# A change to a kernel

A Trainium2 kernel in Tile for eight cores. Each change is traced through the code before it is run; then its result is given, and at the end why.

## The inputs

From the reference program:

~~~python
kernel_name = 'mk_sandwich_d1_jaxref_r4_a225a8'
_drawn_inputs = setup_float32
def setup_float32(seed: int=0):
    np.random.seed(seed)
    _w = jnp.asarray
    def _L0_attn_setup():
        import jax, jax.numpy as jnp
        import numpy as np
        import math
        B, N, D, H = (8, 1024, 256, 16)
        DH = D // H
        key = jax.random.key(0)
        k1, k2, k3, k4 = jax.random.split(key, 4)
        s = 1.0 / math.sqrt(D)
        return {'x': jax.random.normal(k1, (B, N, D), dtype=jnp.float32), 'Wqk': jax.random.normal(k2, (D, D), dtype=jnp.float32) * s, 'Wv': jax.random.normal(k3, (D, D), dtype=jnp.float32) * s, 'Wo': jax.random.normal(k4, (D, D), dtype=jnp.float32) * s, 'tau': jnp.ones((H, 1, 1), dtype=jnp.float32)}
    _L0_attn_in = _L0_attn_setup()
    def _L0_ffn_setup():
        import jax, jax.numpy as jnp
        import numpy as np
        import math
        D_MODEL = 256
        D_FF = 1024
        NUM_EXPERTS = 8
        NUM_SHARED = 1
        E_ROUTED = NUM_EXPERTS - NUM_SHARED
        TOP_K = 2
        CAP_FACTOR = 1.25
        B, S = (4, 512)
        T = B * S
        CAPACITY = math.ceil(CAP_FACTOR * T * TOP_K / E_ROUTED)
        SHARED_SCALE = 1.0
        def _layernorm(x, g, b, eps=1e-05):
            mu = jnp.mean(x, axis=-1, keepdims=True)
            var = jnp.mean((x - mu) ** 2, axis=-1, keepdims=True)
            return (x - mu) * jax.lax.rsqrt(var + eps) * g + b
        key = jax.random.key(0)
        ks = jax.random.split(key, 10)
        s = 0.02
        return {'x': jax.random.normal(ks[0], (B, S, D_MODEL), dtype=jnp.float32), 'ln_g': jnp.ones((D_MODEL,), jnp.float32), 'ln_b': jnp.zeros((D_MODEL,), jnp.float32), 'Wr': jax.random.normal(ks[1], (D_MODEL, E_ROUTED), jnp.float32) * s, 'W1': jax.random.normal(ks[2], (E_ROUTED, D_MODEL, D_FF), jnp.float32) * s, 'W3': jax.random.normal(ks[3], (E_ROUTED, D_MODEL, D_FF), jnp.float32) * s, 'W2': jax.random.normal(ks[4], (E_ROUTED, D_FF, D_MODEL), jnp.float32) * s, 'W1s': jax.random.normal(ks[5], (D_MODEL, D_FF), jnp.float32) * s, 'W3s': jax.random.normal(ks[6], (D_MODEL, D_FF), jnp.float32) * s, 'W2s': jax.random.normal(ks[7], (D_FF, D_MODEL), jnp.float32) * s}
    _L0_ffn_in = _L0_ffn_setup()
    _d = {'L0_attn_x': _L0_attn_in['x'], 'L0_attn_Wqk': _L0_attn_in['Wqk'], 'L0_attn_Wv': _L0_attn_in['Wv'], 'L0_attn_Wo': _L0_attn_in['Wo'], 'L0_attn_tau': _L0_attn_in['tau'], 'L0_ffn_ln_g': _L0_ffn_in['ln_g'], 'L0_ffn_ln_b': _L0_ffn_in['ln_b'], 'L0_ffn_Wr': _L0_ffn_in['Wr'], 'L0_ffn_W1': _L0_ffn_in['W1'], 'L0_ffn_W3': _L0_ffn_in['W3'], 'L0_ffn_W2': _L0_ffn_in['W2'], 'L0_ffn_W1s': _L0_ffn_in['W1s'], 'L0_ffn_W3s': _L0_ffn_in['W3s'], 'L0_ffn_W2s': _L0_ffn_in['W2s']}
    _x0 = _d['L0_attn_x']
    _d['L0_attn_x'] = jax.random.normal(jax.random.fold_in(jax.random.key(0), 1), (4, 2048, 256), dtype=_x0.dtype)
    del _x0
    return _d
def setup_float32(seed=0):
    import zlib
    import numpy as np
    out = dict(_drawn_inputs(seed))
    spreads = {'L0_attn_tau': (1.0, 0.2), 'L0_ffn_ln_g': (1.0, 0.2), 'L0_ffn_ln_b': (0.0, 0.1)}
    factors = {}
    for name, (base, spread) in spreads.items():
        noise = np.random.default_rng([zlib.crc32(name.encode()), seed]).standard_normal(out[name].shape)
        drawn = base * np.exp(spread * noise) if base else spread * noise
        out[name] = jnp.asarray(drawn.astype(out[name].dtype))
    for name, factor in factors.items():
        out[name] = (out[name] * factor).astype(out[name].dtype)
    return out
def setup_inputs():
    return {k: jnp.asarray(v).astype(jnp.bfloat16) for k, v in setup_float32(0).items()}
~~~

## The kernel

This version passes the check below.

~~~python
import math
import numpy as np
import ml_dtypes
from concourse import mybir, bass
from concourse.libnrt import PhysicalAddress, get_dma_mask_from_physical, logical_to_physical_core_id
from concourse.kernels.custom_comms.operand import DstId, remote_transfer
BF = mybir.dt.bfloat16
F32 = mybir.dt.float32
ALU = mybir.AluOpType
ACT = mybir.ActivationFunctionType
AX = mybir.AxisListType
ENG = mybir.EngineType
NT = 8
E = 7
CAP = 732
EPS = 1e-5
ROW = 264
BIG = 16384
NONE = 8192
SLOTS = 128
PRE = 4
C2 = NT * E
def input_shard_spec():
    return {}
def _consts():
    bf = ml_dtypes.bfloat16
    I = np.eye(128, dtype=np.float32)
    J = np.ones((128, 128), np.float32)
    p = np.arange(128)
    tri = np.triu(J, 1)
    W = np.zeros((8, 128, 8, 128), np.float32)
    for pid in range(8):
        for r in range(8):
            W[pid, :, r] = tri - J + (I if r < pid else 0.0)
    cb = np.concatenate([I, -J / 256, I - J / 256, -J / 256, tri, J, p[:, None] // 16 == p[None, :] // 16, -BIG * I, tri - J + 1025 * I, -8 * J], axis=1).astype(bf)
    same = 0.5 * (p[:, None] // 16 == p[None, :] // 16).astype(np.float32)
    mask8 = (p[:, None] // 16 == np.arange(8)[None, :]).astype(np.float32)
    d16 = (p[:, None] % 16 == np.arange(16)[None, :]).astype(np.float32)
    rank = np.broadcast_to(np.arange(E, 0, -1, dtype=np.float32), (128, E))
    eps = np.broadcast_to(np.array([EPS, EPS * EPS, -0.5, -0.5], np.float32), (128, 4))
    cf = np.concatenate([same, mask8, d16, rank, eps, p[:, None] + 1.0], axis=1).astype(np.float32)
    return W.astype(bf).reshape(8, 128, 1024), cb, cf
def kernel(tc, ins, outs):
    nc = tc.nc
    V, G, A_, PE = nc.vector, nc.gpsimd, nc.scalar, nc.tensor
    x = ins["L0_attn_x"]
    out = outs[0]
    Wd, cbd, cfd = _consts()
    Wd = nc.inline_tensor(Wd, name="prefix_w")
    cbd = nc.inline_tensor(cbd, name="const_bf")
    cfd = nc.inline_tensor(cfd, name="const_f")
    A_.preload_act_table_set("natural_log_exp_and_others")
    pid = nc.sync.partition_id()
    xv = x.rearrange("b n d -> (b n) d").rearrange("(j p r) d -> p j (r d)", p=128, r=8)
    outv = out.rearrange("b n d -> (b n) d").rearrange("(j p r) d -> j p r d", p=128, r=8)
    def after(inst, prev):
        if prev is not None:
            tc.add_manual_dep(inst.ins, prev.ins.name, mybir.DependencyInfo(mybir.DependencyClass.Sync, mybir.DependencyReason.DATA), reason="order")
    with tc.sbuf_pool(name="const", bufs=1) as cp, tc.sbuf_pool(name="rot", bufs=2) as rot, tc.psum_pool(name="ps", bufs=7) as pp, tc.psum_pool(name="pw", bufs=1) as pw:
        def T(shape, dt, name):
            return cp.tile(shape, dt, name=name)
        def PS(shape, dt=F32):
            n = 1
            for s in shape[1:]:
                n *= s
            t = pp.tile([128, 512 if dt == F32 else 1024], dt, name="ps" if dt == F32 else "psb", tag="ps", uniquify=True)
            v = t[:, 0:n]
            if len(shape) == 3:
                v = v.rearrange("p (a b) -> p a b", a=shape[1])
            elif len(shape) == 4:
                v = v.rearrange("p (a b c) -> p a b c", a=shape[1], b=shape[2])
            return v
        wp_cm = tc.sbuf_pool(name="wexp", bufs=4)
        wp = wp_cm.__enter__()
        fr_cm = tc.sbuf_pool(name="front", bufs=1)
        fr = fr_cm.__enter__()
        def F(shape, dt, name):
            return fr.tile(shape, dt, name=name)
        xt = T([128, NT, 256], BF, "xt")
        for g in range(4):
            nc.sync.dma_start(out=xt[:, 2 * g:2 * g + 2, :], in_=xv[:, 2 * g:2 * g + 2, bass.ds(pid * 256, 256)])
        cb = T([128, 1280], BF, "cb")
        A_.dma_start(out=cb[:], in_=cbd.ap())
        ident, _, _, _, _, ones, same16, nbig, low, n8 = (cb[:, i * 128:(i + 1) * 128] for i in range(10))
        cen = [cb[:, 256:512], cb[:, 128:384]]
        def wload(eng, ap, k, name, pool=None):
            t = (pool or cp).tile([128, k, ap.shape[-1]], BF, name=name)
            return t, eng.dma_start(out=t[:], in_=ap.rearrange("(k p) f -> p k f", p=128))
        wqk, _ = wload(A_, ins["L0_attn_Wqk"], 2, "wqk", fr)
        cf = T([128, 164], F32, "cf")
        A_.dma_start(out=cf[:], in_=cfd.ap())
        same = cf[:, 0:128]
        nh2 = cf[:, 161:163]
        slot1 = cf[:, 163:164]
        mask8 = cf[:, 128:136]
        d16 = cf[:, 136:152]
        tier = cf[:, 152:159]
        eps1 = cf[:, 159:160]
        eps2 = cf[:, 160:161]
        wv, _ = wload(A_, ins["L0_attn_Wv"], 2, "wv", fr)
        wo, _ = wload(A_, ins["L0_attn_Wo"], 2, "wo", fr)
        wr, _ = wload(A_, ins["L0_ffn_Wr"], 2, "wr")
        taub = T([128, 2], BF, "taub")
        tau = ins["L0_attn_tau"]
        for blk in range(2):
            G.dma_start(out=taub[:, blk:blk + 1], in_=bass.AP(tau, 8 * blk, [[1, 8], [0, 16], [1, 1]]))
        gbb = T([128, 2, 2], BF, "gbb")
        G.dma_start(out=gbb[:, 0, :], in_=ins["L0_ffn_ln_g"].rearrange("(k p) -> p k", p=128))
        G.dma_start(out=gbb[:, 1, :], in_=ins["L0_ffn_ln_b"].rearrange("(k p) -> p k", p=128))
        bB = T([128, 2, 128], BF, "bB")
        G.tensor_copy(bB[:], gbb[:, 1, :, None].to_broadcast([128, 2, 128]))
        wpre = T([128, 1024], BF, "wpre")
        nc.sync.dma_start(out=wpre[:], in_=Wd.ap()[bass.ds(pid, 1)].rearrange("o p f -> (o p) f"))
        hhx = T([128, NT, ROW], BF, "hhx")
        hh = hhx[:, :, 0:256]
        w1s, _ = wload(nc.sync, ins["L0_ffn_W1s"], 2, "w1s")
        w3s, ld = wload(nc.sync, ins["L0_ffn_W3s"], 2, "w3s")
        w2s, ld2 = wload(nc.sync, ins["L0_ffn_W2s"], 8, "w2s")
        x1 = T([128, NT, 256], F32, "x1")
        hT = T([128, 2, 1024], BF, "hT")
        oh = T([128, E, 2, NT], BF, "oh")
        lg = T([128, NT, E], F32, "lg")
        allh = T([128, 8, 2 * C2], BF, "allh")
        D = F([128, 8, 16], F32, "D")
        allD = F([128, 8, 128], F32, "allD")
        tauf = T([128, 2], F32, "tauf")
        G.tensor_scalar(tauf[:], taub[:], 2.0 / math.sqrt(2048.0), None, ALU.mult)
        mtau = T([128, 2, 8], F32, "mtau")
        G.tensor_tensor(mtau[:], mask8[:, None, :].to_broadcast([128, 2, 8]), tauf[:, :, None].to_broadcast([128, 2, 8]), ALU.mult)
        gbf = T([128, 2, 2], F32, "gbf")
        xT = F([128, 2, 1024], BF, "xT")
        qk = F([128, NT, 256], BF, "qk")
        vT = F([128, 2, 1024], BF, "vT")
        st = T([128, NT, 6], F32, "st")
        mv = T([128, NT, 2], F32, "mv")
        rs = T([128, NT], F32, "rs")
        epv = T([128, NT], F32, "epv")
        def stats(g):
            for j in (2 * g, 2 * g + 1):
                V.bn_stats(st[:, j, :], xt[:, j, :])
                V.bn_aggr(mv[:, j, :], st[:, j, :])
        def rstd(h):
            s = slice(4 * h, 4 * h + 4)
            A_.activation(rs[:, s], mv[:, s, 1], ACT.Ln, bias=eps1)
            A_.activation(rs[:, s], rs[:, s], ACT.Exp, scale=-0.5)
        def xpose(g):
            tp = PS([128, 2, 2, 128], BF)
            for j in range(2):
                for k in range(2):
                    PE.transpose(tp[:, k, j, :], xt[:, 2 * g + j, k * 128:(k + 1) * 128], ident)
            A_.copy(xT[:, :, g * 256:(g + 1) * 256].rearrange("p k (j t) -> p k j t", j=2), tp)
        def centre(w, name, eng):
            wc = F([128, 2, 256], BF, name)
            ps = PS([128, 2, 256])
            for m in range(2):
                for k in range(2):
                    PE.matmul(ps[:, m, :], cen[k][:, m * 128:(m + 1) * 128], w[:, k, :], start=(k == 0), stop=(k == 1))
            eng(wc[:], ps)
            return wc
        def qproj(g):
            for j in (2 * g, 2 * g + 1):
                q = PS([128, 256])
                for k in range(2):
                    PE.matmul(q, xT[:, k, j * 128:(j + 1) * 128], wqc[:, k, :], start=(k == 0), stop=(k == 1))
                if j in (1, 3):
                    V.tensor_scalar(qk[:, j, :], q, rs[:, j:j + 1], None, ALU.mult)
                else:
                    A_.activation(qk[:, j, :], q, ACT.Copy, scale=rs[:, j:j + 1])
        prs = {}
        def gram(g):
            dt = PS([128, 2, 128])
            for blk in range(2):
                for t in range(2):
                    c = qk[:, 2 * g + t, blk * 128:(blk + 1) * 128]
                    PE.matmul(dt[:, blk, :], c, c, start=(t == 0), stop=(t == 1))
            prs[g] = rot.tile([128, 2, 8, 16], F32, name="prod")
            V.tensor_tensor(prs[g][:], dt.rearrange("p b (h e) -> p b h e", h=8),
                            mtau[:, :, :, None].to_broadcast([128, 2, 8, 16]), ALU.mult)
        def gred(g):
            V.tensor_reduce(D[:, 2 * g:2 * g + 2, :], prs[g][:].rearrange("p b h e -> p b e h"), AX.X, ALU.add)
        def warm(n):
            for _ in range(n):
                PE.matmul(wps[:], wz[:, 0:128], wz[:], start=True, stop=True)
        def xc(j):
            V.tensor_scalar(x1[:, j, :], xt[:, j, :], mv[:, j, 0:1], None, ALU.subtract)
        ms = tc.manual_schedule(engines={ENG.PE, ENG.Activation, ENG.DVE, ENG.Pool})
        ms.__enter__()
        wz = T([128, 512], BF, "wz")
        wps = pw.tile([128, 512], F32, name="wps")
        V.memset(wz[:], 0.0)
        warm(6)
        xr = T([128, E, ROW], BF, "xr")
        shw = T([128, NT, 256], BF, "shw")
        msk = T([128, E, 2 * NT], F32, "msk")
        msk2 = T([128, E, NT], F32, "msk2")
        for m in (msk, msk2):
            G.memset(m[:], 1.0)
            G.memset(m[:, :, 0:1], 0.0)
        G.memset(hhx[:, :, 256 + E:ROW], 0.0)
        G.memset(shw[:], 0.0)
        G.memset(xr[:], 0.0)
        tki = T([128, 1024], mybir.dt.int32, "tki")
        G.iota(tki[:], pattern=[[1, 1024]], base=-NONE, channel_multiplier=0)
        tok = T([128, 1024], F32, "tok")
        G.tensor_copy(tok[:], tki[:])
        slot = T([128, 1024], BF, "slot")
        G.tensor_copy(slot[:], slot1.to_broadcast([128, 1024]))
        wqc = centre(wqk, "wqc", A_.copy)
        for g in range(4):
            stats(g)
        xpose(0)
        xpose(1)
        rstd(0)
        xpose(2)
        qproj(0)
        xpose(3)
        rstd(1)
        qproj(1)
        gram(0)
        qproj(2)
        gram(1)
        gred(0)
        qproj(3)
        gram(2)
        gred(1)
        gram(3)
        gred(2)
        gred(3)
        G.tensor_scalar(gbf[:, 0], gbb[:, 0], (1.0 + EPS) ** -0.5, None, ALU.mult)
        G.tensor_copy(gbf[:, 1], gbb[:, 1])
        gwr = T([128, 2, E], F32, "gwr")
        for k in range(2):
            G.tensor_scalar(gwr[:, k, :], wr[:, k, :], gbf[:, 0, k:k + 1], None, ALU.mult)
        def split(src, name, n, psum=True):
            t = F([128, 2, 2, n], BF, name)
            if psum:
                f = F([128, 2, n], F32, name + "_f")
                A_.copy(f[:], src)
                src = f[:]
            G.tensor_copy(t[:, 0], src)
            G.tensor_tensor(t[:, 1], src, t[:, 0], ALU.subtract)
            return t
        gws = split(gwr[:], "gws", E, False)
        G.tensor_scalar(epv[:], mv[:, :, 1], EPS, EPS * EPS, ALU.mult, ALU.add)
        vxe = T([128, NT], F32, "vxe")
        G.tensor_scalar(vxe[:], mv[:, :, 1], EPS * EPS / (1.0 + EPS), None, ALU.add)
        with tc.collective(replica_groups=[list(range(8))], shared_outs=[allD[:]], sems=1) as cc:
            (recv,) = cc.sems
            cc.remote_dma_broadcast_einops(allD[:], D[:].rearrange("p a e -> p (a e)"), remote_sem=recv, repeat="R p f -> S p R f")
            for j in range(NT):
                xc(j)
            wvc = centre(wv, "wvc", A_.copy)
            woT = F([128, 2, 256], BF, "woT")
            tp = PS([128, 2, 256], BF)
            for dk in range(2):
                for ck in range(2):
                    PE.transpose(tp[:, dk, ck * 128:(ck + 1) * 128], wo[:, ck, dk * 128:(dk + 1) * 128], ident)
            A_.copy(woT[:], tp)
            ps = PS([128, 2, E])
            for m in range(2):
                for i in range(4):
                    PE.matmul(ps[:, m, :], cen[i % 2][:, m * 128:(m + 1) * 128], gws[:, i // 2, i % 2, :], start=(i == 0), stop=(i == 3))
            wrc = split(ps, "wrc", E)
            for n in range(2):
                for m in range(2):
                    vp = PS([128, 512])
                    for k in range(2):
                        PE.matmul(vp, wvc[:, k, m * 128:(m + 1) * 128], xT[:, k, n * 512:(n + 1) * 512], start=(k == 0), stop=(k == 1))
                    A_.copy(vT[:, m, n * 512:(n + 1) * 512], vp)
            ps = PS([128, 2, E])
            for ck in range(2):
                for i in range(4):
                    PE.matmul(ps[:, ck, :], woT[:, i % 2, ck * 128:(ck + 1) * 128], wrc[:, i // 2, i % 2, :], start=(i == 0), stop=(i == 3))
            Z = split(ps, "Z", E)
            woc = F([128, 2, 256], BF, "woc")
            ps = PS([128, 2, 256])
            for ck in range(2):
                for k in range(2):
                    PE.matmul(ps[:, ck, :], woT[:, k, ck * 128:(ck + 1) * 128], cen[k], start=(k == 0), stop=(k == 1))
            A_.copy(woc[:], ps)
            ps = PS([128, 2, 256])
            for ck in range(2):
                for k in range(2):
                    PE.matmul(ps[:, ck, :], wv[:, k, ck * 128:(ck + 1) * 128], cen[k], start=(k == 0), stop=(k == 1))
            cc.wait_inc(recv, 16, acquire=[allD[:]])
        dot = F([128, 8, 16], F32, "dot")
        red = V.tensor_reduce(dot[:].rearrange("p a e -> p (a e)"), allD[:].rearrange("p r f -> p f r"), AX.X, ALU.add)
        wvs = split(ps, "wvs", 256)
        w1, w3, w2 = [], [], []
        hist = [red, red]
        def wexp(e):
            for lst, nm, k in ((w1, "W1", 2), (w3, "W3", 2), (w2, "W2", 8)):
                t = wp.tile([128, k, 2048 // k], BF, name=nm.lower())
                d = nc.sync.dma_start(out=t[:], in_=ins["L0_ffn_" + nm][e].rearrange("(k p) f -> p k f", p=128))
                after(d, hist[-2])
                hist.append(d)
                lst.append(t)
        for e in range(4):
            wexp(e)
        dg = F([128, 8, 16], F32, "dg")
        V.tensor_tensor(dg[:], dot[:], d16[:, None, :].to_broadcast([128, 8, 16]), ALU.mult)
        q2e = PS([128, 128])
        PE.matmul(q2e, same, dg[:].rearrange("p a e -> p (a e)"), start=True, stop=True)
        xw = PS([128, NT, E])
        for j in range(NT):
            for i in range(4):
                PE.matmul(xw[:, j, :], xT[:, i % 2, j * 128:(j + 1) * 128], wrc[:, i // 2, i % 2, :], start=(i == 0), stop=(i == 3))
        lgx = T([128, NT, E], F32, "lgx")
        A_.copy(lgx[:], xw)
        bw = PS([128, E])
        for k in range(2):
            PE.matmul(bw, bB[:, k, :], wr[:, k, :], start=(k == 0), stop=(k == 1))
        bwr = T([128, E], F32, "bwr")
        A_.copy(bwr[:], bw)
        warm(4)
        l1 = F([128, 8, 16], F32, "l1")
        V.tensor_tensor(l1[:].rearrange("p a e -> p (a e)"), dot[:].rearrange("p a e -> p (a e)"), q2e, ALU.subtract)
        mx = T([128, 8], F32, "mx")
        V.tensor_reduce(mx[:], l1[:], AX.X, ALU.max)
        V.tensor_tensor(l1[:], l1[:], mx[:, :, None].to_broadcast([128, 8, 16]), ALU.subtract)
        A_.activation(l1[:], l1[:], ACT.Exp)
        A_.preload_act_table_set("silu_and_others")
        sm = T([128, 8], F32, "sm")
        V.tensor_reduce(sm[:], l1[:], AX.X, ALU.add)
        V.reciprocal(sm[:], sm[:])
        le = F([128, 8, 16], BF, "le")
        V.tensor_tensor(le[:], l1[:], sm[:, :, None].to_broadcast([128, 8, 16]), ALU.mult)
        A = F([128, 8, 8, 16], BF, "A")
        Al = F([128, 8, 8, 16], BF, "Al")
        T1 = F([128, 4, 2, 256], BF, "T1")
        ln = F([128, 8, 16], F32, "ln")
        G.tensor_tensor(ln[:], l1[:], sm[:, :, None].to_broadcast([128, 8, 16]), ALU.mult)
        G.tensor_tensor(ln[:], ln[:], le[:], ALU.subtract)
        for g in range(4):
            G.tensor_tensor(Al[:, 2 * g:2 * g + 2], ln[:, 2 * g:2 * g + 2, None, :].to_broadcast([128, 2, 8, 16]),
                            mask8[:, None, :, None].to_broadcast([128, 2, 8, 16]), ALU.mult)
        for g in range(4):
            V.tensor_tensor(A[:, 2 * g:2 * g + 2], le[:, 2 * g:2 * g + 2, None, :].to_broadcast([128, 2, 8, 16]),
                            same16.rearrange("p (h e) -> p h e", h=8)[:, None].to_broadcast([128, 2, 8, 16]), ALU.mult)
        def mix(g):
            t1 = PS([128, 2, 256])
            for blk in range(2):
                PE.matmul(t1[:, blk, :], A[:, 2 * g + blk].rearrange("p h e -> p (h e)"), woc[:, blk, :], start=True, stop=True)
            A_.copy(T1[:, g], t1)
        ssq = T([128, NT], F32, "ssq")
        cov = T([128, NT], F32, "cov")
        rsy = T([128, NT], F32, "rsy")
        vh = T([128, NT], F32, "vh")
        rsh = T([128, NT], F32, "rsh")
        gT = T([128, 8, 1024], BF, "gT")
        def h_a(g):
            ys = []
            for t in range(2):
                j = 2 * g + t
                y = PS([128, 256])
                for k in range(2):
                    PE.matmul(y, vT[:, k, j * 128:(j + 1) * 128], T1[:, g, k, :], start=(k == 0), stop=(k == 1))
                ys.append(y)
            def sq(t):
                j = 2 * g + t
                jk = rot.tile([128, 256], BF, name="jk")
                A_.activation(jk[:], ys[t], ACT.Square, scale=1.0 / 16.0, accum_out=ssq[:, j:j + 1])
            def cv(t):
                j = 2 * g + t
                jv = rot.tile([128, 256], BF, name="jv")
                V.scalar_tensor_tensor(jv[:], ys[t], 2.0 / 256.0, xt[:, j, :], ALU.mult, ALU.mult, accum_out=cov[:, j:j + 1])
            sq(0)
            cv(1)
            sq(1)
            cv(0)
            s = slice(2 * g, 2 * g + 2)
            V.tensor_tensor(rsy[:, s], ssq[:, s], epv[:, s], ALU.add)
            G.tensor_tensor(rsy[:, s], rsy[:, s], nh2, ALU.pow)
            return ys
        def h_b(g, y):
            js = (2 * g, 2 * g + 1)
            for j in js:
                V.scalar_tensor_tensor(vh[:, j:j + 1], rsy[:, j:j + 1], ssq[:, j:j + 1], cov[:, j:j + 1], ALU.mult, ALU.add)
            V.scalar_tensor_tensor(x1[:, js[0], :], y[0], rsy[:, js[0]:js[0] + 1], x1[:, js[0], :], ALU.mult, ALU.add)
            for j in js:
                V.scalar_tensor_tensor(vh[:, j:j + 1], vh[:, j:j + 1], rsy[:, j:j + 1], vxe[:, j:j + 1], ALU.mult, ALU.add)
            G.tensor_tensor(rsh[:, 2 * g:2 * g + 2], vh[:, 2 * g:2 * g + 2], nh2, ALU.pow)
            V.scalar_tensor_tensor(x1[:, js[1], :], y[1], rsy[:, js[1]:js[1] + 1], x1[:, js[1], :], ALU.mult, ALU.add)
        def h_h(g):
            for t in range(2):
                j = 2 * g + t
                if t:
                    V.tensor_scalar(hh[:, j, :], x1[:, j, :], rsh[:, j:j + 1], None, ALU.mult)
                else:
                    A_.activation(hh[:, j, :], x1[:, j, :], ACT.Copy, scale=rsh[:, j:j + 1])
        def h_c(g):
            tp = PS([128, 2, 256], BF)
            for k in range(2):
                for t in range(2):
                    PE.transpose(tp[:, k, t * 128:(t + 1) * 128], hh[:, 2 * g + t, k * 128:(k + 1) * 128], ident)
            s = slice(g * 256, (g + 1) * 256)
            for k in range(2):
                A_.activation(hT[:, k, s], tp[:, k, :], ACT.Identity, bias=gbf[:, 1, k:k + 1], scale=gbf[:, 0, k:k + 1])
        pend = {}
        def mm(n, m):
            a = PS([128, 512])
            b = PS([128, 512])
            for w, d in ((w1s, a), (w3s, b)):
                for k in range(2):
                    PE.matmul(d, w[:, k, m * 128:(m + 1) * 128], hT[:, k, n * 512:(n + 1) * 512], start=(k == 0), stop=(k == 1))
            pend[n, m] = [a, b]
        def silu(n, m):
            sa = rot.tile([128, 512], BF, name="sa", bufs=3)
            A_.activation(sa[:], pend[n, m][0], ACT.Silu)
            pend[n, m][0] = sa
        def shv(n, m):
            sa, b = pend.pop((n, m))
            V.tensor_tensor(gT[:, m, n * 512:(n + 1) * 512], sa[:], b, ALU.mult)
        def sh(n, m):
            mm(n, m)
            silu(n, m)
        def shared(n, m):
            sh(n, m)
            shv(n, m)
        def router_t():
            ps = PS([128, 2, 4, E])
            for g in range(4):
                for blk in range(2):
                    for i, (a, z) in enumerate(((A, 0), (A, 1), (Al, 0))):
                        PE.matmul(ps[:, blk, g, :], a[:, 2 * g + blk].rearrange("p h e -> p (h e)"), Z[:, z, blk, :], start=(i == 0), stop=(i == 2))
            return ps.rearrange("p k b e -> p k (b e)")
        def router_u(TZ):
            ps = PS([128, 2, 4 * E])
            for m in range(2):
                for i, (k, a, z) in enumerate(((0, 0, 0), (1, 0, 0), (0, 0, 1), (1, 0, 1), (0, 1, 0), (1, 1, 0))):
                    PE.matmul(ps[:, m, :], wvs[:, a, k, m * 128:(m + 1) * 128], TZ[:, z, k, :], start=(i == 0), stop=(i == 5))
            return ps
        def router_x(U):
            xu = PS([128, NT, E])
            for j in range(NT):
                b = j // 2
                for i in range(4):
                    PE.matmul(xu[:, j, :], xT[:, i % 2, j * 128:(j + 1) * 128], U[:, i // 2, i % 2, b * E:(b + 1) * E], start=(i == 0), stop=(i == 3))
            return xu
        bc = lambda v: v[:, :, None].to_broadcast([128, NT, E])
        ys = {}
        mix(0)
        mix(1)
        warm(2)
        ys[0] = h_a(0)
        mix(2)
        warm(2)
        ys[1] = h_a(1)
        mix(3)
        warm(2)
        h_b(0, ys[0])
        ys[2] = h_a(2)
        TZ = split(router_t(), "TZ", 4 * E)
        h_h(0)
        h_b(1, ys[1])
        ys[3] = h_a(3)
        U = split(router_u(TZ), "U", 4 * E)
        h_c(0)
        warm(4)
        h_h(1)
        h_b(2, ys[2])
        h_c(1)
        warm(1)
        xu = router_x(U)
        h_h(2)
        h_b(3, ys[3])
        mm(0, 0)
        silu(0, 0)
        h_h(3)
        mm(0, 1)
        V.tensor_tensor(lg[:], xu, bc(rsy), ALU.mult)
        shv(0, 0)
        V.tensor_tensor(lg[:], lg[:], lgx[:], ALU.add)
        h_c(2)
        silu(0, 1)
        h_c(3)
        V.tensor_tensor(lg[:], lg[:], bc(rsh), ALU.mult)
        shv(0, 1)
        V.tensor_tensor(lg[:], lg[:], bwr[:, None, :].to_broadcast([128, NT, E]), ALU.add)
        fr_cm.__exit__(None, None, None)
        lt_cm = tc.sbuf_pool(name="late", bufs=1)
        lt = lt_cm.__enter__()
        m1 = T([128, NT], F32, "m1")
        m2 = T([128, NT], F32, "m2")
        tt = T([128, NT, E], F32, "tt")
        tb = T([128, NT], F32, "tb")
        l2 = T([128, NT, E], F32, "l2")
        pje = lambda v: v.rearrange("p e j -> p j e")
        def top(src, mx, o):
            yield V.tensor_reduce(mx[:], src[:], AX.X, ALU.max)
            yield V.tensor_tensor(tt[:], src[:], bc(mx), ALU.is_equal)
            yield V.tensor_tensor(tt[:], tt[:], tier[:, None, :].to_broadcast([128, NT, E]), ALU.mult)
            yield V.tensor_reduce(tb[:], tt[:], AX.X, ALU.max)
            yield V.tensor_tensor(pje(o), tt[:], bc(tb), ALU.is_equal)
        def choose():
            yield from top(lg, m1, oh[:, :, 0, :])
            yield V.scalar_tensor_tensor(l2[:], pje(oh[:, :, 0, :]), -1e30, lg[:], ALU.mult, ALU.add)
            yield from top(l2, m2, oh[:, :, 1, :])
        ch = choose()
        for m in range(2, 6):
            shared(0, m)
            next(ch)
            next(ch)
        sh(0, 6)
        for _ in ch:
            pass
        shv(0, 6)
        with tc.collective(replica_groups=[list(range(8))], shared_outs=[allh[:]], sems=1) as cc:
            (recv,) = cc.sems
            cc.remote_dma_broadcast_einops(allh[:], oh[:].rearrange("p e c j -> p (e c j)"), remote_sem=recv, repeat="R p f -> S p R f")
            cc.wait_inc(recv, 16, acquire=[allh[:]])
        g1 = T([128, NT], F32, "g1")
        g2 = T([128, NT], F32, "g2")
        ga = T([128, NT, E], F32, "ga")
        gb = T([128, NT, E], F32, "gb")
        gate = hhx[:, :, 256:256 + E]
        G.tensor_tensor(g1[:], m1[:], m2[:], ALU.subtract)
        A_.activation(g1[:], g1[:], ACT.Tanh, scale=0.5)
        G.tensor_scalar(g2[:], g1[:], -0.5, 0.5, ALU.mult, ALU.add)
        G.tensor_scalar(g1[:], g1[:], 0.5, 0.5, ALU.mult, ALU.add)
        G.tensor_tensor(ga[:], pje(oh[:, :, 0, :]), bc(g1), ALU.mult)
        G.tensor_tensor(gb[:], pje(oh[:, :, 1, :]), bc(g2), ALU.mult)
        G.tensor_tensor(gate, ga[:], gb[:], ALU.add)
        hrow = nc.dram_tensor("hrow", [1024, ROW], BF).ap()
        G.dma_start(out=hrow.rearrange("(j p) c -> p j c", p=128), in_=hhx[:])
        shared(0, 7)
        shared(1, 0)
        sh(1, 1)
        P = PS([128, 2 * C2])
        tot = PS([128, 2 * C2])
        PE.matmul(P, nbig, oh[:].rearrange("p e c j -> p (e c j)"), start=True, stop=False)
        for r in range(8):
            PE.matmul(tot, ones, allh[:, r, :], start=(r == 0), stop=(r == 7))
        for r in range(8):
            PE.matmul(P, wpre[:, r * 128:(r + 1) * 128], allh[:, r, :], start=False, stop=(r == 7))
        inc = T([128, 2 * C2], F32, "inc")
        V.tensor_tensor_scan(inc[:], msk[:].rearrange("p e j -> p (e j)"), tot, 0.0, ALU.mult, ALU.subtract)
        K = T([128, E, 2, NT], BF, "K")
        V.scalar_tensor_tensor(K[:].rearrange("p e c j -> p (e c j)"), P, float(BIG - CAP), inc[:], ALU.add, ALU.is_lt)
        shv(1, 1)
        sh(1, 2)
        P2 = PS([128, E, NT])
        t2 = PS([128, E, NT])
        PE.matmul(P2, n8, ones[:, 0:C2].rearrange("p (e j) -> p e j", e=E), start=True, stop=False)
        for c in range(2):
            PE.matmul(t2, ones, K[:, :, c, :], start=(c == 0), stop=(c == 1))
        for c in range(2):
            PE.matmul(P2, low, K[:, :, c, :], start=False, stop=(c == 1))
        inc2 = T([128, E, NT], F32, "inc2")
        V.tensor_tensor_scan(inc2[:].rearrange("p e j -> p (e j)"), msk2[:].rearrange("p e j -> p (e j)"), t2.rearrange("p e j -> p (e j)"), 0.0, ALU.mult, ALU.add)
        scb = T([128, E, NT], BF, "scb")
        V.tensor_tensor(scb[:], P2, inc2[:], ALU.add)
        most = T([128, 1], mybir.dt.int32, "most")
        V.tensor_reduce(most[:], inc2[:, :, NT - 1], AX.X, ALU.max)
        shv(1, 2)
        sh(1, 3)
        xe = lt.tile([128, 2, E, 128], BF, name="xe")
        ye = lt.tile([128, E, 256], BF, name="ye")
        ST = lt.tile([128, E, 1024], BF, name="ST")
        rcv = lt.tile([128, NT, 8, 256], BF, name="rcv")
        idf = T([128, E, 2], F32, "idf")
        idx = T([128, E], mybir.dt.uint32, "idx")
        gs = T([128, E], F32, "gs")
        scw = {}
        scd = nc.dram_tensor("scd", [E, 1024], BF).ap()
        def spread():
            ps = PS([128, 128], BF)
            PE.transpose(ps[0:C2, :], scb[:].rearrange("p e j -> p (e j)"), ident)
            sct = T([C2, 128], BF, "sct")
            A_.copy(sct[:], ps[0:C2, :])
            nc.sync.dma_start(out=scd.rearrange("e (j p) -> (e j) p", p=128), in_=sct[:])
        def bload(e):
            scw[e] = rot.tile([128, 1024], BF, name="scw", bufs=4)
            nc.sync.dma_start(out=scw[e][:], in_=scd[e:e + 1, :].to_broadcast([128, 1024]))
        def find(e):
            jk = rot.tile([128, 1024], BF, name="jx", bufs=1)
            V.scalar_tensor_tensor(jk[:], scw[e][:], slot1, tok[:], ALU.is_equal, ALU.mult, accum_out=idf[:, e, 0:1])
            G.tensor_scalar(idx[:, e:e + 1], idf[:, e, 0:1], float(NONE), None, ALU.add)
            G.indirect_dma_start(out=xr[:, e, :], out_offset=None, in_=hrow, in_offset=bass.IndirectOffsetOnAxis(ap=idx[:, e:e + 1], axis=0),
                                 bounds_check=1023, oob_is_err=False)
        def bcast(e):
            scw[e] = rot.tile([128, 1024], BF, name="scw", bufs=4)
            for h in range(2):
                ps = PS([128, 512])
                c = slice(h * 512, h * 512 + 512)
                for j in range(4):
                    PE.matmul(ps[:, j * 128:(j + 1) * 128], scb[:, e, 4 * h + j:4 * h + j + 1].to_broadcast([128, 128]), ident, start=True, stop=True)
                jk = rot.tile([128, 1024], BF, name="jx", bufs=1)[:, c]
                V.scalar_tensor_tensor(jk, ps, slot1, tok[:, c], ALU.is_equal, ALU.mult, accum_out=idf[:, e, h:h + 1])
                A_.copy(scw[e][:, c], ps)
            G.tensor_scalar(idx[:, e:e + 1], idf[:, e, 0:1], idf[:, e, 1:2], float(NONE), ALU.add, ALU.add)
            G.indirect_dma_start(out=xr[:, e, :], out_offset=None, in_=hrow, in_offset=bass.IndirectOffsetOnAxis(ap=idx[:, e:e + 1], axis=0),
                                 bounds_check=1023, oob_is_err=False)
        def select(e):
            V.tensor_scalar(ST[:, e], scw[e][:], slot1, None, ALU.is_equal)
        def rows(e):
            tp = PS([128, 2, 128], BF)
            for k in range(2):
                PE.transpose(tp[:, k, :], xr[:, e, k * 128:(k + 1) * 128], ident)
            for k in range(2):
                A_.activation(xe[:, k, e, :], tp[:, k, :], ACT.Identity, bias=gbf[:, 1, k:k + 1], scale=gbf[:, 0, k:k + 1])
            G.tensor_copy(gs[:, e:e + 1], xr[:, e, 256 + e:257 + e])
        def shared_out(j, o, stop):
            for m in range(8):
                PE.matmul(o, gT[:, m, j * 128:(j + 1) * 128], w2s[:, m, :], start=(m == 0), stop=stop and m == 7)
        def pre(j):
            o = PS([128, 256])
            shared_out(j, o, True)
            A_.copy(shw[:, j, :], o)
        def up(e, h, ge):
            a = PS([128, 512])
            b = PS([128, 512])
            for w, d in ((w1, a), (w3, b)):
                for m in range(4):
                    for k in range(2):
                        PE.matmul(d[:, m * 128:(m + 1) * 128], w[e][:, k, (h * 4 + m) * 128:(h * 4 + m + 1) * 128], xe[:, k, e, :], start=(k == 0), stop=(k == 1))
            sa = rot.tile([128, 512], BF, name="sa", bufs=3)
            A_.activation(sa[:], a, ACT.Silu)
            V.tensor_tensor(ge[:, h * 4:h * 4 + 4, :].rearrange("p m s -> p (m s)"), sa[:], b, ALU.mult)
        def down(e, ge):
            yp = PS([128, 256])
            for m in range(8):
                PE.matmul(yp, ge[:, m, :], w2[e][:, m, :], start=(m == 0), stop=(m == 7))
            return A_.activation(ye[:, e, :], yp, ACT.Copy, scale=gs[:, e:e + 1])
        spread()
        bcast(0)
        shv(1, 3)
        for e in range(1, 4):
            bload(e)
        for m in range(4, 8):
            shared(1, m)
        select(0)
        bload(4)
        for e in (1, 2, 3):
            find(e)
            select(e)
            if e < 3:
                bload(e + 4)
        for j in range(PRE):
            if j == PRE - 1:
                rows(0)
            pre(2 * j + 1)
        over = nc.values_load(most[0:1, 0:1], min_val=0, max_val=1024) > SLOTS
        ges = {}
        for e in range(E):
            ges[e] = rot.tile([128, 8, 128], BF, name="ge")
            up(e, 0, ges[e])
            if e:
                last = down(e - 1, ges[e - 1])
            if e + 1 < E:
                rows(e + 1)
            up(e, 1, ges[e])
            if e == E - 1:
                A_.preload_act_table_set("natural_log_exp_and_others")
            if e + 4 < E:
                find(e + 4)
                select(e + 4)
            if 0 < e and e + 3 < E:
                wexp(e + 3)
        with tc.If(over):
            flat = rcv[:].rearrange("p j r d -> p (j r d)")
            A_.preload_act_table_set("silu_and_others")
            go = T([128, E, NT], F32, "go")
            goe = T([128, 1, NT], F32, "goe")
            V.tensor_scalar(go[:], scb[:], float(SLOTS), None, ALU.is_gt)
            V.tensor_tensor(go[:], go[:], gate.rearrange("p j e -> p e j"), ALU.mult)
            fw = [flat[:, i * 2048:(i + 1) * 2048].rearrange("p (k f) -> p k f", k=k) for i, k in ((0, 2), (1, 2), (2, 8))]
            fg = flat[:, 6144:14336].rearrange("p (m t) -> p m t", m=8)
            with tc.For_i(0, E, 1) as e:
                for t, nm, k in zip(fw, ("W1", "W3", "W2"), (2, 2, 8)):
                    nc.sync.dma_start(out=t, in_=ins["L0_ffn_" + nm][bass.ds(e, 1)].rearrange("o (k p) f -> p (o k) f", p=128))
                V.tensor_copy(goe[:], go[:, bass.ds(e, 1), :])
                for n in range(2):
                    for m in range(8):
                        ab = [PS([128, 512]), PS([128, 512])]
                        for w, d in zip(fw, ab):
                            for k in range(2):
                                PE.matmul(d, w[:, k, m * 128:(m + 1) * 128], hT[:, k, n * 512:(n + 1) * 512], start=(k == 0), stop=(k == 1))
                        sa = rot.tile([128, 512], BF, name="sa", bufs=3)
                        A_.activation(sa[:], ab[0], ACT.Silu)
                        V.tensor_tensor(fg[:, m, n * 512:(n + 1) * 512], sa[:], ab[1], ALU.mult)
                for j in range(NT):
                    o = PS([128, 256])
                    for m in range(8):
                        PE.matmul(o, fg[:, m, j * 128:(j + 1) * 128], fw[2][:, m, :], start=(m == 0), stop=(m == 7))
                    V.scalar_tensor_tensor(shw[:, j, :], o, goe[:, 0, j:j + 1], shw[:, j, :], ALU.mult, ALU.add)
            A_.preload_act_table_set("natural_log_exp_and_others")
        last = down(E - 1, ges[E - 1])
        recvb = [rcv[:, j] for j in range(NT)]
        sto = T([128, NT, 6], F32, "sto")
        mvo = T([128, NT, 2], F32, "mvo")
        rso = T([128, NT], F32, "rso")
        nmo = T([128, NT], F32, "nmo")
        def comb_a(j):
            c = slice(j, j + 1)
            o = PS([128, 256])
            if j % 2 == 0:
                shared_out(j, o, False)
            PE.matmul(o, ident, shw[:, j, :], start=(j % 2 == 1), stop=False)
            for e in range(E):
                PE.matmul(o, ST[:, e, j * 128:(j + 1) * 128], ye[:, e, :], start=False, stop=(e == E - 1))
            V.bn_stats(sto[:, j, :], o)
            V.bn_aggr(mvo[:, j, :], sto[:, j, :])
            A_.activation(rso[:, c], mvo[:, j, 1:2], ACT.Ln, bias=eps1)
            A_.activation(rso[:, c], rso[:, c], ACT.Exp, scale=-0.5)
            return o
        def comb_b(j, o):
            c = slice(j, j + 1)
            V.tensor_scalar(nmo[:, c], mvo[:, j, 0:1], rso[:, c], mv[:, j, 0:1], ALU.mult, ALU.subtract)
            t = rot.tile([128, 256], F32, name="t")
            V.scalar_tensor_tensor(t[:], o, rso[:, c], x1[:, j, :], ALU.mult, ALU.add)
            V.tensor_scalar(rcv[:, j, 0, :], t[:], nmo[:, c], None, ALU.subtract)
        with tc.collective(replica_groups=[list(range(8))], shared_outs=[rcv[:]], sems=NT) as cc:
            order = [1, 3, 5, 7, 0, 2, 4, 6]
            def send(j):
                for arm in tc.SwitchCoreId([ENG.Pool], n=128):
                    rank = arm.logical % 8
                    ps = int(arm) % 128
                    pd = logical_to_physical_core_id(arm.logical - rank, arm.node_id_4, trn_type="TRN2")
                    engs = [q for q in range(16) if get_dma_mask_from_physical(ps, pd) >> q & 1][:8]
                    pa = PhysicalAddress.from_phys(pd)
                    if rank:
                        cc.remote_dma_fused([remote_transfer(dst_ids=[DstId(rid=pa.rid, pnc=pa.pnc)], dma_engine_mask=sum(1 << q for q in engs),
                                                             remote_sem=cc.sems[j].sem, src=rcv[:, j, 0, :], dst=recvb[j][:, rank, :])])
                    else:
                        if j == order[0]:
                            cc.wait_entry_barrier(synchronizes=[])
                        cc.wait_inc(cc.sems[j], 7 * len(engs), acquire=[recvb[j]])
                nc.sync.dma_start(out=outv[j], in_=recvb[j], cond=(pid < 1))
            held = None
            for j in order:
                o = comb_a(j)
                if held:
                    comb_b(*held)
                    send(held[0])
                held = j, o
                if j == order[-1]:
                    comb_b(*held)
                    send(j)
                    held = None
        ms.__exit__(None, None, None)
        lt_cm.__exit__(None, None, None)
        wp_cm.__exit__(None, None, None)
~~~

## The check

Each version is built for the chip and then run in the instruction-level simulator with its race detector on. The run must end, and the outputs must be finite and agree with the reference within bounds. A version can fail by a data race, a semaphore race, a deadlock, NaN or inf, wrong values, a read of memory that it has not written, or a refusal by the build. The simulator fills memory that was never written with NaN and refuses most reads of bytes that still belong to an earlier tile. Tile gives a tile its slot at its first write; tiles of one tag take their slots in the order in which the code first writes them, while other ready work may be reordered; a deadlock over slots is found when the kernel is built. The race detector takes semaphore waits and drains, with what follows from them, as order. Queue order serves between TensorE's matmuls and transposes, except in the row-tile case below; on another engine it does not order a compute instruction's write after an earlier compute instruction's read, whatever the distance. It also counts as data races, when nothing orders them, two engines on one PSUM bank and 32-partition quadrant, reads included; two matmuls from different row tiles of one tiling mode into one bank and quadrant; and two Pool instructions in which different Q7 cores both read or both write the same 16 partitions, the cores being counted from each operand's start partition. A wait on an engine's compute instruction covers its earlier compute instructions. Most reads of SBUF or PSUM bytes last written under another tensor's name are refused, padding included.

## Change 1, to the kernel above

~~~diff
--- before.py
+++ after.py
@@ -525,7 +525,8 @@
         G.dma_start(out=hrow.rearrange("(j p) c -> p j c", p=128), in_=hhx[:])
         shared(0, 7)
         shared(1, 0)
-        sh(1, 1)
+        shared(1, 1)
+        sh(1, 2)
         P = PS([128, 2 * C2])
         tot = PS([128, 2 * C2])
         PE.matmul(P, nbig, oh[:].rearrange("p e c j -> p (e c j)"), start=True, stop=False)
@@ -537,8 +538,8 @@
         V.tensor_tensor_scan(inc[:], msk[:].rearrange("p e j -> p (e j)"), tot, 0.0, ALU.mult, ALU.subtract)
         K = T([128, E, 2, NT], BF, "K")
         V.scalar_tensor_tensor(K[:].rearrange("p e c j -> p (e c j)"), P, float(BIG - CAP), inc[:], ALU.add, ALU.is_lt)
-        shv(1, 1)
-        sh(1, 2)
+        shv(1, 2)
+        sh(1, 3)
         P2 = PS([128, E, NT])
         t2 = PS([128, E, NT])
         PE.matmul(P2, n8, ones[:, 0:C2].rearrange("p (e j) -> p e j", e=E), start=True, stop=False)
@@ -550,10 +551,8 @@
         V.tensor_tensor_scan(inc2[:].rearrange("p e j -> p (e j)"), msk2[:].rearrange("p e j -> p (e j)"), t2.rearrange("p e j -> p (e j)"), 0.0, ALU.mult, ALU.add)
         scb = T([128, E, NT], BF, "scb")
         V.tensor_tensor(scb[:], P2, inc2[:], ALU.add)
-        most = T([128, 1], mybir.dt.int32, "most")
-        V.tensor_reduce(most[:], inc2[:, :, NT - 1], AX.X, ALU.max)
-        shv(1, 2)
-        sh(1, 3)
+        shv(1, 3)
+        sh(1, 4)
         xe = lt.tile([128, 2, E, 128], BF, name="xe")
         ye = lt.tile([128, E, 256], BF, name="ye")
         ST = lt.tile([128, E, 1024], BF, name="ST")
@@ -624,10 +623,12 @@
             return A_.activation(ye[:, e, :], yp, ACT.Copy, scale=gs[:, e:e + 1])
         spread()
         bcast(0)
-        shv(1, 3)
+        most = T([128, 1], mybir.dt.int32, "most")
+        V.tensor_reduce(most[:], inc2[:, :, NT - 1], AX.X, ALU.max)
+        shv(1, 4)
         for e in range(1, 4):
             bload(e)
-        for m in range(4, 8):
+        for m in range(5, 8):
             shared(1, m)
         select(0)
         bload(4)
@@ -637,7 +638,7 @@
             if e < 3:
                 bload(e + 4)
         for j in range(PRE):
-            if j == PRE - 1:
+            if j == PRE - 2:
                 rows(0)
             pre(2 * j + 1)
         over = nc.values_load(most[0:1, 0:1], min_val=0, max_val=1024) > SLOTS
@@ -645,10 +646,10 @@
         for e in range(E):
             ges[e] = rot.tile([128, 8, 128], BF, name="ge")
             up(e, 0, ges[e])
+            if e + 1 < E:
+                rows(e + 1)
             if e:
                 last = down(e - 1, ges[e - 1])
-            if e + 1 < E:
-                rows(e + 1)
             up(e, 1, ges[e])
             if e == E - 1:
                 A_.preload_act_table_set("natural_log_exp_and_others")
@@ -657,6 +658,14 @@
                 select(e + 4)
             if 0 < e and e + 3 < E:
                 wexp(e + 3)
+        order = [1, 3, 5, 7, 0, 2, 4, 6]
+        def routed(j, o, es, first, last):
+            for e in es:
+                PE.matmul(o, ST[:, e, j * 128:(j + 1) * 128], ye[:, e, :], start=first and e == es[0], stop=last and e == es[-1])
+        acc = {}
+        for j in order[:2]:
+            acc[j] = PS([128, 256])
+            routed(j, acc[j], range(E - 1), True, False)
         with tc.If(over):
             flat = rcv[:].rearrange("p j r d -> p (j r d)")
             A_.preload_act_table_set("silu_and_others")
@@ -693,12 +702,16 @@
         nmo = T([128, NT], F32, "nmo")
         def comb_a(j):
             c = slice(j, j + 1)
-            o = PS([128, 256])
-            if j % 2 == 0:
-                shared_out(j, o, False)
-            PE.matmul(o, ident, shw[:, j, :], start=(j % 2 == 1), stop=False)
-            for e in range(E):
-                PE.matmul(o, ST[:, e, j * 128:(j + 1) * 128], ye[:, e, :], start=False, stop=(e == E - 1))
+            if j in acc:
+                o = acc[j]
+                PE.matmul(o, ident, shw[:, j, :], start=False, stop=False)
+                routed(j, o, [E - 1], False, True)
+            else:
+                o = PS([128, 256])
+                if j % 2 == 0:
+                    shared_out(j, o, False)
+                PE.matmul(o, ident, shw[:, j, :], start=(j % 2 == 1), stop=False)
+                routed(j, o, range(E), False, True)
             V.bn_stats(sto[:, j, :], o)
             V.bn_aggr(mvo[:, j, :], sto[:, j, :])
             A_.activation(rso[:, c], mvo[:, j, 1:2], ACT.Ln, bias=eps1)
@@ -711,7 +724,6 @@
             V.scalar_tensor_tensor(t[:], o, rso[:, c], x1[:, j, :], ALU.mult, ALU.add)
             V.tensor_scalar(rcv[:, j, 0, :], t[:], nmo[:, c], None, ALU.subtract)
         with tc.collective(replica_groups=[list(range(8))], shared_outs=[rcv[:]], sems=NT) as cc:
-            order = [1, 3, 5, 7, 0, 2, 4, 6]
             def send(j):
                 for arm in tc.SwitchCoreId([ENG.Pool], n=128):
                     rank = arm.logical % 8
~~~

### Trace

**Step 1. Inventory of the diff.**
- Hunk 1: `sh(1, 1)` becomes `shared(1, 1)` and `sh(1, 2)`. Touches tag `ps`, tag `sa`, `gT[:, 1]`.
- Hunk 2: `shv(1, 1)`/`sh(1, 2)` become `shv(1, 2)`/`sh(1, 3)` after `K`.
- Hunk 3: `most` leaves this place; `shv(1, 3)`/`sh(1, 4)` stand here.
- Hunk 4: `most` is made after `bcast(0)`, then `shv(1, 4)`; the loop becomes `range(5, 8)`.
- Hunk 5: `rows(0)` at `j == PRE - 2`.
- Hunk 6: `rows(e + 1)` goes ahead of `down(e - 1)`.
- Hunk 7: `order` moves up; `routed` is new; two `ps` tiles `acc[1]`, `acc[3]` accumulate experts 0 to 5 before `tc.If(over)`.
- Hunk 8: `comb_a` finishes those tiles, or uses `routed` for the rest.
- Hunk 9: the old `order` line is removed.

**Step 2. Is each `gT` block for n = 1 still made once?** m = 0 and 1 come from `shared`. m = 2, 3 and 4 come from `sh` followed by `shv(1, 2)`, `shv(1, 3)`, `shv(1, 4)`. m = 5, 6 and 7 come from the loop. That is eight blocks, and each `pend.pop` follows its `mm`. The first reader for n = 1 is `shared_out(5)` in `pre(5)`, after all of them.

**Step 3. Slots in hunks 1 to 4.** Tag `ps` has seven slots. At `P`, `tot` the pending pair of (1, 2) makes four. The scan into `inc` reads `tot` and `K` reads `P`, both before `shv(1, 2)`. Then (1, 3) plus `P2`, `t2` is four, and (1, 4) plus `spread`'s tile and two `bcast` tiles is five. Tag `sa` has three slots, with one pending at each of these points. Could DVE wait on something queued behind it? `shv(1, 2)` stands after `K`, whose matmuls come after the (1, 2) matmuls on PE and need no later DVE result. The order has no cycle.

**Step 4. `most`.** Its writer is `V.tensor_reduce(most[:], inc2[:, :, NT - 1], AX.X, ALU.max)`. It reads `inc2`, a bufs=1 constant-pool tile that nothing rewrites. The only reader is `nc.values_load(most[0:1, 0:1], ...)`, after the `pre` loop. Shape, type and pool are unchanged, so the write still comes first under the same name.

**Step 5. `rows(0)` one trip earlier.** For j = 0 and 1 only `pre(1)` and `pre(3)` run; at j = 2, `rows(0)` and then `pre(5)`. It reads `xr[:, 0, :]`, gathered in `bcast(0)` well above. Pool's `gs` copy follows the gathers of 1 to 3 in both versions. Tile tracks the gather as the writer of `xr`, so moving the call costs at most a stall.

**Step 6. `rows(e + 1)` before `down(e - 1)`.** Trip 0: `up(0,0)`, `rows(1)`, no `down`, `up(0,1)`, then `find(4)`. Trip 3: `up(3,0)`, `rows(4)`, `down(2)`; `find(4)` was issued in trip 0. Trip 5: `rows(6)`; `find(6)` was issued in trip 2. Trip 6: no `rows`, then `down(5)`. Every gather is thus issued at least two trips before its reader. `rows` writes `xe[:, :, e+1]` and `gs[:, e+1:e+2]`; `down` reads `gs[:, e-1:e]` and writes `ye[:, e-1]`, so they share no columns.

In slots, `up(e,0)` takes two, `rows` one, `down` one, and `up(e,1)` two: six of seven even if none had been freed. For weights, `wexp(4)` in trip 1 reuses expert 0's slots, whose last reader `down(0)` stands earlier in trip 1. The swap does not cross it.

**Step 7. Operands of `acc`.** `routed(j, acc[j], range(E - 1), True, False)` runs for j = 1 and 3 with e = 0..5. `ST[:, 0..3]` comes from the early `select` calls; 4 and 5 come from trips 0 and 1. `ye[:, 0..5]` comes from `down(0)` to `down(5)`, the last in trip 6. `ye[:, 6]` is not read there; `routed(j, o, [E - 1], False, True)` reads it after `down(E - 1, ges[E - 1])`. No operand is read before its write.

**Step 8. Accumulation bits.** Only e = 0 has start true. Then come e = 1..5, the `ident` matmul on `shw`, and e = 6, with stop true only at the end. The Trainium skill's PSUM page says a start matmul clears the bits of its own 2 KiB bank in the quadrants written. `PS` makes a full bank per tile, so `acc[1]` and `acc[3]` do not clear each other, and `down`'s start goes to another bank. Columns 0 to 255 keep their set bits, so later matmuls add. Each sum has the same seven experts plus `shw`; only the fp32 order differs. Both j are odd, so `pre` has already put the shared expert into `shw`, and skipping `shared_out` is right.

**Step 9. The overflow branch with two tiles held.** Does it corrupt or starve them? The branch updates `shw`, which the held tiles take in only after it, so overflow rows still count. Its `fw` and `fg` are views of `rcv`, apart from `ST` and `ye`.

In PSUM, a loop pass makes 32 `ab` tiles and 8 `o` tiles. If slots went strictly by turn, the eighth tile after `acc[1]` would wait for it, while `acc[1]`'s last reader, `comb_b(1, o)`, is after the block: a deadlock at build. The allocation, however, takes a slot from a free pool, so five slots remain. Each `ab` pair is freed by `Silu` and the DVE multiply inside the body, and each `o` by its `scalar_tensor_tensor`. Two pairs fit in flight, and one suffices for progress.

**Step 10. Tail.** After the block `down(6)` takes one slot besides the two held. `comb_a(1)`, `comb_a(3)`, `comb_b(1)` then free the first; `comb_a(5)` takes a new one while `acc[3]` is held. `bn_stats` on DVE reads the bank after PE's final matmul, a tracked dependency on the tile. ACT never reads `o`, so no other engine enters the bank.

**Step 11. Small items.** `order` is defined before `acc`, `send` and the last loop. `routed` uses bf16 `ST` and `ye` with fp32 PSUM, as the old expert matmuls did. Parameter `last` is local to `routed`. No SBUF tile is added. The activation preloads still enclose the same functions: `Copy` and `Identity` are fillers, and `Ln`/`Exp` follow the reload.

**Step 12. Weighing.** No place shows a fault. The riskiest addition is the pair of PSUM tiles held across `tc.If(over)`. Free-pool allocation with five remaining slots closes its slot question, and `routed(j, o, [E - 1], False, True)` after the block closes the accumulation without a second clear. The residual doubt is a stricter slot order in the loop, which would appear as a deadlock at build. The forecast is a pass.

Verdict before the run: it passes the check (chance of passing: 82 in 100).

### Result

The version deadlocked.

~~~text
concourse.bass_interp.DeadlockException: Deadlock detected!
Tile ps_1572 (needed by I-1550, BassTileConditionalBlock from kernel.py::669) is waiting for a slot of tag 'ps' (without tag= or offset=, a tile's tag is its name) of pool 'ps' (bufs=7); only 2 of that tag's slots are held (by ps_1536, ps_1543), but this control-flow block can't start until as many are free as its body uses.
If the tiles on a line above must be live at the same time, raise bufs= for their tag or give some of them another tag.
Core 0, ins I-1798, InstMatmult from kernel.py::622 deadlocked waiting for instruction I-1787, InstMatmult from kernel.py::694 to start in instruction I-1798
Core 0, ins I-1798, InstMatmult from kernel.py::622 deadlocked waiting for instruction I-1550, BassTileConditionalBlock from kernel.py::669 to start in instruction I-1798
Core 0, ins I-1799, InstMatmult from kernel.py::622 deadlocked waiting for instruction I-1798, InstMatmult from kernel.py::622 to start in instruction I-1799
Core 0, ins I-1799, InstMatmult from kernel.py::622 deadlocked waiting for instruction I-1787, InstMatmult from kernel.py::694 to start in instruction I-1799
Core 0, ins I-1800, InstMatmult from kernel.py::622 deadlocked waiting for instruction I-1799, InstMatmult from kernel.py::622 to start in instruction I-1800
Core 0, ins I-1802, InstMatmult from kernel.py::622 deadlocked waiting for instruction I-1801, InstMatmult from /op
~~~

## Why change 1 failed

Another version passed the same check. Against the failing version:

~~~diff
--- before.py
+++ after.py
@@ -675,13 +675,14 @@
             V.tensor_tensor(go[:], go[:], gate.rearrange("p j e -> p e j"), ALU.mult)
             fw = [flat[:, i * 2048:(i + 1) * 2048].rearrange("p (k f) -> p k f", k=k) for i, k in ((0, 2), (1, 2), (2, 8))]
             fg = flat[:, 6144:14336].rearrange("p (m t) -> p m t", m=8)
+            fps = [PS([128, 512]) for _ in range(4)]
             with tc.For_i(0, E, 1) as e:
                 for t, nm, k in zip(fw, ("W1", "W3", "W2"), (2, 2, 8)):
                     nc.sync.dma_start(out=t, in_=ins["L0_ffn_" + nm][bass.ds(e, 1)].rearrange("o (k p) f -> p (o k) f", p=128))
                 V.tensor_copy(goe[:], go[:, bass.ds(e, 1), :])
                 for n in range(2):
                     for m in range(8):
-                        ab = [PS([128, 512]), PS([128, 512])]
+                        ab = fps[2 * (m % 2):2 * (m % 2) + 2]
                         for w, d in zip(fw, ab):
                             for k in range(2):
                                 PE.matmul(d, w[:, k, m * 128:(m + 1) * 128], hT[:, k, n * 512:(n + 1) * 512], start=(k == 0), stop=(k == 1))
@@ -689,7 +690,7 @@
                         A_.activation(sa[:], ab[0], ACT.Silu)
                         V.tensor_tensor(fg[:, m, n * 512:(n + 1) * 512], sa[:], ab[1], ALU.mult)
                 for j in range(NT):
-                    o = PS([128, 256])
+                    o = fps[j % 4][:, 0:256]
                     for m in range(8):
                         PE.matmul(o, fg[:, m, j * 128:(j + 1) * 128], fw[2][:, m, :], start=(m == 0), stop=(m == 7))
                     V.scalar_tensor_tensor(shw[:, j, :], o, goe[:, 0, j:j + 1], shw[:, j, :], ALU.mult, ALU.add)
~~~

The message states the deciding rule: the control-flow block "can't start until as many are free as its body uses" of tag `ps`. The change makes two `ps` tiles before `with tc.If(over):`, in `acc[j] = PS([128, 256])` for j = 1 and 3. Their last matmuls and reads (`routed(j, o, [E - 1], False, True)`, `V.bn_stats`, `comb_b`) all stand after the block. So two of seven slots, which the message lists as held by `ps_1536` and `ps_1543`, are held across it and five are free.

The body writes 2 × 8 × 2 = 32 `ab` tiles and 8 `o` tiles in one `For_i` body, 40 `PS` calls under a tag of seven slots. Its use therefore exceeds five, most simply all seven; the message prints no count. The block waits for slots that only later instructions can free. Those instructions, in turn, wait for the block: the `InstMatmult` I-1798 waits for I-1550, the conditional block.

The repair makes `fps = [PS([128, 512]) for _ in range(4)]` and takes `ab` and `o` from those four tiles. The body then uses four slots, and 2 + 4 = 6 fits in seven. That cures the cycle: the held tiles stay held and the block's demand shrinks. In the kernel before the change the same body passed because no `ps` tile was live across the `If`.

On a chip. The build stops while the instructions are being ordered, so no program exists and nothing reaches a chip.

The trace in hindsight. Step 9 went wrong. It asked the right question, named a build deadlock as the danger, then closed it with "so five slots remain" and "one suffices for progress". It assumed that the branch draws slots one at a time from the pool while it runs. The block is scheduled as one unit and its slots must be free before it starts. The printed code showed both sides: 40 `PS` calls in the body against `bufs=7`, and `acc` tiles whose last readers follow the block.

Step 9 also miscounts the strict turn: with seven slots it is the seventh tile after `acc[1]`, not the eighth, that would wait for its slot.

Step 12 rested the pass on the same assumption.

Step 6 has a smaller slip in "Every gather is thus issued at least two trips before its reader". That holds for experts 4 to 6, each gathered three trips ahead, but `find(1)` and `find(2)` stand before the loop and `rows(1)` and `rows(2)` run in trips 0 and 1; each gather still precedes its reader, so nothing fails by it. Its slot sum, two plus one plus one plus two, is six as stated. Step 8's accumulation argument is consistent with the repaired version, which keeps those lines and passed.

To carry over. When a change keeps tiles live across a Tile `If` whose block does not use them, count the slots of that tag which the whole block uses, loop body included and up to `bufs`, and require that many free besides the held ones before the block starts; do not rely on recycling inside the body to lower the demand.
